# A change to a kernel

A Trainium2 kernel in raw Bass. Each change is traced through the code before it is run; then its result is given, and at the end why.

## The inputs

The reference program's inputs, by name, type and shape:

~~~text
x: float32 [32, 64, 1024]
itok_B_0_15: int32 [32]
itok_B_3_7: int32 [32]
L0_cond_weights: float32 [16, 64, 64]
L0_ffn_weight: float32 [1024, 1024]
L0_ffn_lora_A: float32 [8, 1024, 16]
L0_ffn_lora_B: float32 [8, 16, 1024]
L0_ffn_gw1: float32 [32, 1024]
L0_ffn_gb1: float32 [32]
L0_ffn_ln_gamma: float32 [32]
L0_ffn_ln_beta: float32 [32]
L0_ffn_gw2: float32 [8, 32]
L0_ffn_gb2: float32 [8]
L1_cond_weight: float32 [8, 1024, 1024]
L1_ffn_w_gate: float32 [2752, 1024]
L1_ffn_w_up: float32 [2752, 1024]
L1_ffn_w_down: float32 [1024, 2752]
~~~

## The kernel

This version passes the check below. Parts that the changes do not touch are left out, as marked.

~~~python
from contextlib import ExitStack
import concourse.bass as bass
from concourse import mybir
F32 = mybir.dt.float32
F16 = mybir.dt.float16
I8 = mybir.dt.int8
I32 = mybir.dt.int32
U8 = mybir.dt.uint8
ALU = mybir.AluOpType
ACT = mybir.ActivationFunctionType
X = mybir.AxisListType.X
ds = bass.ds
P = 128
NB, SEQ, D = 32, 64, 1024
NTOK = NB * SEQ
NT = NTOK // P
KC = D // P
H = D // 2
E, R, GH = 8, 16, 32
ER = E * R
CAPACITY = 3 * NTOK // E
NADP = 8
NSLOT = (NB + NADP) // 2
INNER = 2752
IC = (INNER + P - 1) // P
LAST = INNER - (IC - 1) * P
GRP = 512
NG = NTOK // GRP
TPG = GRP // P
READ_DUMMY, WRITE_DUMMY, SECOND_DUMMY = NB, NB + 2, NB + 3
ACT_COLS = (NB + 4) * SEQ
ACT_SCALE = 2.0 ** 4
WGT_SCALE = 2.0 ** 10
PROD = ACT_SCALE * WGT_SCALE
INTER_SCALE = 2.0 ** 6
LN_EPS = 1e-5
Q_EPS = 1e-5
NPIECE = 16
PIECE = INNER * D // P // NPIECE
F_PERM, F_COND, F_READ, F_WRITE, F_SECOND, F_RANK, F_ADP, F_CUM, F_USED = 0, 32, 64, 84, 104, 124, 144, 152, 160
NFIELD = 161
def build_program(nc, x, adapter_id, cond_id, cond_w, w0, lora_a, lora_b, gw1, gb1, ln_g, ln_b, gw2, gb2,
                  w1, w_gate, w_up, w_down, out):
    ctx = ExitStack()
    with ctx:
        def sb(name, shape, dt):
            return ctx.enter_context(nc.sbuf_tensor(name, shape, dt))
        def sem(name):
            return ctx.enter_context(nc.semaphore(name))
        w1t_dram = nc.dram_tensor("w1t_scratch", [NADP, KC, P, 2 * KC * P], F16, kind="Internal").ap()
        x1_dram = nc.dram_tensor("x1_scratch", [NTOK, D], F32, kind="Internal").ap()
        act_t = sb("act_t", [P, 2, KC, ACT_COLS], F16)
        region_q = sb("region_q", [P, 66 * 1024], U8)
# ... lines 54 to 56 left out
        def view(region, kb, dims, dt):
            n = 1
            for d in dims:
                n *= d
            at = int(kb * 1024)
            size = {F32: 4, I32: 4, F16: 2, I8: 1}[dt]
            v = region[:, at:at + n * size].bitcast(dt)
            names = "abcd"[:len(dims)]
            if len(dims) == 1:
                return v
            return v.rearrange(f"p ({' '.join(names)}) -> p {' '.join(names)}", **dict(zip(names, dims)))
        w_nat = [view(region_q, 4 * i, [D], F32) for i in range(4)]
        w_split = [view(region_q, 16 + 4 * i, [2, KC, P], F16) for i in range(4)]
        x_nat = [view(region_q, 32 + 4 * i, [D], F32) for i in range(2)]
        x1_nat = [view(region_q, 40 + 4 * i, [D], F32) for i in range(2)]
        mix_nat = [x_nat[0], x_nat[1], view(region_q, 48, [D], F32), view(region_q, 52, [D], F32)]
        gw1_nat = x1_nat[0]
        tmpw_t = view(region_q, 48, [2, NTOK], F16)
        lora_a_nat = view(region_q, 56, [KC, E, R], F32)
        lora_b_nat = x1_nat[1]
        lb = view(region_q, 60, [2, D], F16)
        gate_prod = view(region_q, 16, [NT // 2, E, GH], F32)
        w0_t = view(region_w, 0, [KC, 2, KC, P], F16)
        cond_bd = view(region_w, 32, [NT, P], F32)
        tmp = view(region_w, 40, [NT, ER + GH], F32)
        ag = view(region_w, 50, [2, KC, ER + GH], F16)
        tmpw = view(region_s, 0, [NT, E, R], F32)
        w1_t = region_w[:, :].bitcast(F16).rearrange("p (b o s k c) -> p b o s k c", b=2, o=KC, s=2, k=KC)
        z_nat = [view(region_q, 36 + 4 * i, [D], F32) for i in range(2)]
        stat_in = [view(region_q, 18 * i, [3, PIECE], F32) for i in range(2)]
        q_gate = view(region_q, 0, [KC, IC * P], I8)
        q_up = view(region_q, 22, [KC, IC * P], I8)
        q_down = view(region_q, 44, [IC, D], I8)
        inter = view(region_w, 0, [2, IC, GRP], F16)
        gate_s = [view(region_w, 44 + 2 * i, [GRP], F32) for i in range(2)]
        res = [view(region_w, 48 + 4 * i, [D], F32) for i in range(TPG)]
        wq_nat = [view(region_w, 48 + 4 * i, [D], F32) for i in range(3)]
        wide = [view(region_g, 2 * i, [D], F16) for i in range(4)]
        wq_early = [[view(region_q, 4 * i, [D], F32) for i in range(3)],
                    [view(region_q, 52 + 4 * i, [D], F32) for i in range(3)]]
        q16 = [view(region_s, 2 * i, [D], F16) for i in range(3)]
        le_mask = view(region_s, 6, [D], F16)
        ident = sb("ident", [P, P], F32)
        ident16 = sb("ident16", [P, P], F16)
        ones = sb("ones", [P, P], F32)
        g1b = sb("g1b", [P, GH], F32)
        lng = sb("lng", [P, GH], F32)
        lnb = sb("lnb", [P, GH], F32)
        g2w = view(region_q, 64, [E * GH], F32)
        g2b = sb("g2b", [P, E], F32)
        iota_i = sb("iota_i", [P, NB], I32)
        part_i = sb("part_i", [P, 1], I32)
        iota = sb("iota", [P, NB], F32)
        stat = sb("stat", [P, 3, NPIECE], F32)
        ssum = sb("ssum", [P, 4], F32)
        mean = sb("mean", [P, 4], F32)
        thr = sb("thr", [P, 4], F32)
        nthr = sb("nthr", [P, 4], F32)
        inter_c = sb("inter_c", [P, 1], F32)
        out_c = sb("out_c", [P, 1], F32)
        ixi = sb("ixi", [1, NFIELD], I32)
        ids_row_i = view(region_g, 0, [NB], I32)[0:NB]
# ... lines 119 to 122 left out
        ix_adp_r, ix_key_r, ix_tmp, ix_onehot, ix_adp_b, ix_lt, ix_le, ix_shift, ix_pair, ix_run, ix_upto = \
            [ix_rows[:, i, :] for i in range(11)]
        ix_pair, ix_run, ix_upto = ix_pair[:, 0:NSLOT], ix_run[:, 0:NADP], ix_upto[:, 0:NADP]
        ix_part, ix_adp, ix_cnd, ix_key, ix_rank, ix_adps, ix_adps1, ix_first, ix_since, ix_start, ix_new, \
            ix_before, ix_gm, ix_nxt, ix_used, ix_last = [ix_cols[:, i:i + 1] for i in range(16)]
        ix_v = [ix_cols[:, 16 + i:17 + i] for i in range(4)]
        hid = view(region_g, 2, [NT, GH], F32)
        hid2 = gate_prod[:, 0:2, :, :].rearrange("p a b c -> p (a b c)").rearrange("p (a b) -> p a b", a=NT)
        row = view(region_g, 4, [8, NT], F32)
        gts = view(region_g, 5, [6, NT, E], F32)
        cnt = sb("cnt", [P, 2, E], F32)
        okay = sb("okay", [P, 2, E], F32)
        pair = [ctx.enter_context(nc.psum_tensor(f"pair{i}", [P, D], F32)) for i in range(4)]
        ix_ps = pair[0]
        def bank16(i):
            return pair[i // 2][:, (i % 2) * H:(i % 2 + 1) * H].bitcast(F16)
        ids_loaded = sem("ids_loaded")
        small_loaded = sem("small_loaded")
        gw1_loaded = sem("gw1_loaded")
        lora_loaded = sem("lora_loaded")
        w_loaded = [sem(f"w_loaded{i}") for i in range(4)]
        mix_loaded = [sem(f"mix_loaded{i}") for i in range(4)]
        x_loaded = [sem(f"x_loaded{i}") for i in range(2)]
# ... lines 146 to 179 left out
        x1_stored = [sem(f"x1_stored{i}") for i in range(2)]
# ... lines 181 to 184 left out
        stat_step = sem("stat_step")
        mean_done = sem("mean_done")
        scales_ready = sem("scales_ready")
# ... lines 188 to 192 left out
        z_low = sem("z_low")
        wq_loaded = [sem(f"wq_loaded{i}") for i in range(3)]
        mask_ready = sem("mask_ready")
        zeroed = sem("zeroed")
        q_ready = sem("q_ready")
        q_transposed = sem("q_transposed")
        q_stored = sem("q_stored")
# ... lines 200 to 202 left out
        down_step = sem("down_step")
# ... lines 204 to 208 left out
        down_done = sem("down_done")
# ... lines 210 to 216 left out
        w1t_rows = w1t_dram.rearrange("a o p n -> (a o) p n")
        def loop(eng, start, end):
            return nc.Fori(start, end, engines=bass.OrderedEngineSet([eng.engine]), hint_back_edge=True)
        def wait_if(eng, sem, n):
            if not isinstance(n, int) or n > 0:
                eng.wait_ge(sem, n)
        def at(a, i):
            if isinstance(i, int):
                return a[:, i]
            names = "bcd"[:len(a.shape) - 2]
            return a[:, ds(i, 1)].rearrange(f"p x {' '.join(names)} -> p (x {names[0]}) {' '.join(names[1:])}")
        def widen_half(g, ic):
            return (ic + g) % 2
        def down_slot(g, c):
            return 2 * ((c % 4 // 2 + g) % 2) + c % 2
        def chunked(a):
            return a.rearrange("p (k c) -> p k c", k=KC)
        def field(eng, at, i, hi, least=0):
            return eng.value_load(ixi[0:1, ds(at + i, 1)], min_val=least, max_val=hi)
        NPREP0 = KC
        W0_PAIR = (3, 1, 0, 2)
        INDEX_ALL = 7
        def prep_slot(r1):
            return r1 % 2 if r1 < KC else r1 % 4
        def loads(t, q):
            return 16 * (2 + (KC // 2 if q < 2 else 0) + t - 1)
        def stores(t, q):
            return 16 * ((KC // 2 if q < 2 else 0) + t - 2)
        block = ctx.enter_context(nc.Block())
        @block.sync
        def _(sp):
            def load_w(rows, r, slot):
                wait_if(sp, w_transposed, r - 3)
                sp.dma_start(w_nat[slot], rows).then_inc(w_loaded[slot], 16)
            def load_pair(dst, done, t):
                b0 = field(sp, F_PERM, 2 * t, NB - 1)
                b1 = field(sp, F_PERM, 2 * t + 1, NB - 1)
                sp.dma_start(dst[0:SEQ, :], x_rows[ds(b0 * SEQ, SEQ), :]).then_inc(done, 16)
                sp.dma_start(dst[SEQ:P, :], x_rows[ds(b1 * SEQ, SEQ), :]).then_inc(done, 16)
            def load_mix(t, slot):
                wait_if(sp, y_done, t - 3)
                load_pair(mix_nat[slot], mix_loaded[slot], t)
                c0 = field(sp, F_COND, 2 * t, 15)
                c1 = field(sp, F_COND, 2 * t + 1, 15)
                sp.dma_start(at(cond_bd[0:SEQ], t)[:, 0:SEQ], cond_rows[ds(c0 * SEQ, SEQ), :])\
                  .then_inc(mix_loaded[slot], 16)
                sp.dma_start(at(cond_bd[SEQ:P], t)[:, SEQ:P], cond_rows[ds(c1 * SEQ, SEQ), :])\
                  .then_inc(mix_loaded[slot], 16)
            wd_view = w_down.rearrange("(t p) i -> p t i", p=P)
            def load_q(ic, place, again, last=False):
                n = LAST if last else P
                for kind, src in enumerate((w_gate, w_up)):
                    if again:
                        sp.wait_ge(q_ready, 3 * ic - 2 + kind)
                    sp.dma_start(place[kind][0:n, :], src[(IC - 1) * P:INNER, :] if last else src[ds(ic * P, P), :])\
                      .then_inc(wq_loaded[kind], 16)
                if again:
                    sp.wait_ge(q_ready, 3 * ic)
                sp.dma_start(place[2].rearrange("p (t i) -> p t i", t=KC)[:, :, 0:n],
                             wd_view[:, :, (IC - 1) * P:INNER] if last else wd_view[:, :, ds((ic - 1) * P + P, P)])\
                  .then_inc(wq_loaded[2], 16)
# ... lines 278 to 295 left out
            for dst, src in ((g1b[:, :], gb1), (lng[:, :], ln_g), (lnb[:, :], ln_b),
                             (g2w, gw2.rearrange("e h -> (e h)")), (g2b[:, :], gb2)):
                sp.dma_start(dst, src.partition_broadcast(P)).then_inc(small_loaded, 16)
            sp.wait_ge(index_ready, INDEX_ALL)
            row_0 = field(sp, F_ADP, 0, NADP - 1) * D
# ... lines 301 to 322 left out
            def load_rank(r):
                sp.dma_start(region_w[:, ((r + 1) % 2) * 32768:((r + 1) % 2 + 1) * 32768].bitcast(F16)
                             .rearrange("p (o n) -> p o n", o=KC),
                             w1t_dram[r].rearrange("o p n -> p o n")).then_inc(w1_loaded, 16)
# ... lines 327 to 332 left out
            for r in range(1, NADP):
                before = field(sp, F_CUM, r - 2, NSLOT, least=1) if r >= 2 else None
                with sp.If(used > r):
                    for s in range(4):
                        sp.wait_ge(w_stored[s], stores(2 * r + 2, s))
                    sp.wait_ge(w1_loaded, 16 * r)
                    if r >= 2:
                        sp.wait_ge(z_done, before)
                    load_rank(r)
            sp.wait_ge(z_done, NSLOT)
            load_q(0, wq_nat, False)
            with sp.Fori(1, IC - 1) as ic:
                load_q(ic, wq_nat, True)
            load_q(IC - 1, wq_nat, True, last=True)
            def load_res(m, slot):
                sp.dma_start(res[slot], x1_dram[ds(m * P, P), :]).then_inc(res_loaded[slot], 16)
            def store_out(m, slot):
                b0 = field(sp, F_PERM, 2 * m, NB - 1)
                b1 = field(sp, F_PERM, 2 * m + 1, NB - 1)
                sp.wait_ge(res_done, m + 1)
                sp.dma_start(out_rows[ds(b0 * SEQ, SEQ), :], res[slot][0:SEQ, :]).then_inc(out_stored[slot], 16)
                sp.dma_start(out_rows[ds(b1 * SEQ, SEQ), :], res[slot][SEQ:P, :]).then_inc(out_stored[slot], 16)
            sp.wait_ge(q_ready, 3 * IC)
            for s in range(2):
                sp.wait_ge(x1_stored[s], 16 * NT // 2)
            for s in range(TPG):
                load_res(s, s)
            for s in range(TPG):
                store_out(s, s)
            with sp.Fori(1, NG) as g:
                for s in range(TPG):
                    sp.wait_ge(out_stored[s], 32 * g)
                    load_res(TPG * g + s, s)
                for s in range(TPG):
                    store_out(TPG * g + s, s)
            for s in range(TPG):
                sp.wait_ge(out_stored[s], 32 * NG)
        @block.gpsimd
        def _(pool):
# ... lines 372 to 374 left out
            pool.memset(ident[:, :], 0.0).then_inc(consts_ready, 1)
            pool.memset(ident16[:, :], 0.0).then_inc(consts_ready, 1)
            pool.memset(cond_bd, 0.0).then_inc(consts_ready, 1)
            pool.wait_ge(consts_ready, 6)
# ... lines 379 to 382 left out
            def widen_up(g, ic, s):
                if g == 0:
                    pool.wait_ge(q_stored, 3 * ic + 2)
                pool.tensor_copy(chunked(wide[2 * widen_half(g, s) + 1]), q_up[:, :, ds(ic * P, P)])\
                    .then_inc(up_wide, 1)
            def low_inter(g, ic, s):
                pool.wait_ge(inter_high, g * IC + ic + 1)
                pool.tensor_tensor(at(inter[:, 1], ic), gate_s[s], at(inter[:, 0], ic), ALU.subtract)\
                    .then_inc(inter_low, 1)
            for g in range(NG):
                wait_if(pool, down_step, g * (IC - 2))
                widen_up(g, 0, 0)
                wait_if(pool, down_done, TPG * g)
                widen_up(g, 1, 1)
                with pool.Fori(0, IC // 2 - 1) as i:
# ... lines 398 to 404 left out
        def _(pe):
            def transpose8(dst, src, idn):
                for k in range(KC):
                    mm = pe.transpose(dst[:, k * P:(k + 1) * P], src[:, k * P:(k + 1) * P], idn[:, :])
                return mm
            def prep(r, slot, loads, p, free):
                pe.wait_ge(w_loaded[slot], loads)
                wait_if(pe, w_low, free)
                transpose8(pair[p], w_nat[slot], ident).then_inc(w_transposed, 1)
            def ix_sum(dst, lhs, rhs):
                return pe.matmul(dst, lhs, rhs, start=True, stop=True)
# ... lines 416 to 443 left out
            def mix(t, slot, s, loads):
                pe.wait_ge(mix_loaded[slot], loads)
                wait_if(pe, y_low, t - 1)
                for k in range(KC):
                    mm = pe.matmul(pair[s][:, k * P:(k + 1) * P], mix_nat[slot][:, k * P:(k + 1) * P],
                                   at(cond_bd, t), start=True, stop=True)
                mm.then_inc(y_done, 1)
            def gate(t, s):
                pe.wait_ge(y_low, t + 1)
                wait_if(pe, tmp_copied, t - 1)
                dst = pair[2][:, s * H:s * H + ER + GH]
                n = 0
                for k in range(KC):
                    for a, b in ((0, 0), (0, 1), (1, 0)):
                        mm = pe.matmul(dst, act_t[:, a, k, ds(t * P, P)], ag[:, b, k, :],
                                       start=(n == 0), stop=(n == 3 * KC - 1))
                        n += 1
                mm.then_inc(tmp_done, 1)
# ... lines 462 to 477 left out
            def main(t, s, q):
                if q == 0:
                    wait_if(pe, acc_released, t - 1)
                for k in (2 * q, 2 * q + 1):
                    for a, b in ((0, 0), (0, 1), (1, 0)):
                        for h in range(2):
                            pe.matmul(pair[s][:, h * H:(h + 1) * H], act_t[:, a, k, ds(t * P, P)],
                                      w0_t[:, 4 * h:4 * h + 4, b, k, :],
                                      start=(k == 0 and a + b == 0), stop=False)
            def lora(t, s):
                for a, b in ((0, 0), (0, 1), (1, 0)):
                    for h in range(2):
                        mm = pe.matmul(pair[s][:, h * H:(h + 1) * H], tmpw_t[:, a, ds(t * P, P)],
                                       lb[:, b, h * H:(h + 1) * H], start=False, stop=(a == 1))
                mm.then_inc(main_done, 1)
            def turn_x1(t, s):
                pe.wait_ge(acc_released, t + 1)
                wait_if(pe, x1_low, t)
                transpose8(pair[2], x1_nat[s], ident).then_inc(x1_transposed, 1)
# ... lines 497 to 501 left out
            pe.matmul(pair[3][:, 0:2 * E], ones[:, :], cnt[:, :, :].rearrange("p a b -> p (a b)"),
                      start=True, stop=True).then_inc(counted, 1)
            pe.wait_ge(tmpw_ready, 1)
            pe.wait_ge(tmp_copied, NT)
# ... lines 506 to 529 left out
            with loop(pe, 1, NT // 2) as i:
                layer0(i)
            def linear(k, s):
                rank = field(pe, F_RANK, k, NADP - 1)
                at = field(pe, F_READ, k, NB * SEQ)
                pe.wait_ge(w1_loaded, rank * 16 + 16)
                wait_if(pe, z_copied_a, k - 1)
                wait_if(pe, z_copied_v, k - 1)
                buf = (rank + 1) % 2
                n = 0
                for c in range(KC):
                    for a, b in ((0, 0), (0, 1), (1, 0)):
                        for h in range(2):
                            mm = pe.matmul(pair[s][:, h * H:(h + 1) * H], act_t[:, a, c, ds(at, P)],
                                           w1_t[:, ds(buf, 1), 4 * h:4 * h + 4, b, c, :].rearrange("p x o c -> p (x o) c"),
                                           start=(n == 0), stop=(n == 3 * KC - 1))
                        n += 1
                mm.then_inc(z_done, 1)
            def linear_t(k, s):
                pe.wait_ge(z_copied_a, k + 1)
                pe.wait_ge(z_copied_v, k + 1)
                pe.wait_ge(x1_low, NT) if isinstance(k, int) and k == 0 else wait_if(pe, z_low, k)
                transpose8(pair[2], z_nat[s], ident).then_inc(z_transposed, 1)
            pe.wait_ge(consts_ready, 9)
            def layer1(i):
                linear(2 * i + 1, 1)
                linear_t(2 * i, 0)
                linear(2 * i + 2, 0)
                linear_t(2 * i + 1, 1)
            pe.wait_ge(x1_low, 2)
            pe.wait_ge(acc_released, NT)
            linear(0, 0)
            turn_x1(NT - 1, 1)
            linear(1, 1)
            linear_t(0, 0)
            pe.wait_ge(x1_low, NT)
            linear(2, 0)
            linear_t(1, 1)
            with loop(pe, 1, NSLOT // 2 - 1) as i:
                layer1(i)
            linear(NSLOT - 1, 1)
            linear_t(NSLOT - 2, 0)
            linear_t(NSLOT - 1, 1)
            pe.wait_ge(stat_summed, 1)
            pe.matmul(pair[3][:, 0:3], ones[:, :], ssum[:, 0:3], start=True, stop=True).then_inc(mean_done, 1)
            def turn_q(ic, first=False):
                for kind in range(3):
                    pe.wait_ge(q_ready, 3 * ic + kind + 1)
                    if not first:
                        pe.wait_ge(q_stored, 3 * ic - 2 + kind)
                    transpose8(bank16(4 + kind), q16[kind], ident16).then_inc(q_transposed, 1)
            def gate_up(g, ic, s):
                n = g * IC + ic
                pe.wait_ge(gate_wide, n + 1)
                pe.wait_ge(up_wide, n + 1)
                wait_if(pe, prod_done, n - 1)
                half = widen_half(g, s)
                for w, dst in ((wide[2 * half], pair[0]), (wide[2 * half + 1], pair[1])):
                    for k in range(KC):
                        for a in range(2):
                            mm = pe.matmul(dst[:, s * H:(s + 1) * H], w[:, k * P:(k + 1) * P],
                                           act_t[:, a, k, g * GRP:(g + 1) * GRP],
                                           start=(k == 0 and a == 0), stop=(k == KC - 1 and a == 1))
                mm.then_inc(gu_done, 1)
            def down(ic, tt, slot):
                for a in range(2):
                    for h in range(2):
                        mm = pe.matmul(pair[tt][:, h * H:(h + 1) * H], at(inter[:, a], ic)[:, tt * P:(tt + 1) * P],
                                       wide[slot][:, h * H:(h + 1) * H],
                                       start=(isinstance(ic, int) and ic == 0 and a == 0),
                                       stop=(isinstance(ic, int) and ic == IC - 1 and a == 1))
                return mm
            def down_chunk(g, ic, c):
                pe.wait_ge(down_wide[c % 2], IC // 2 * g + (ic - c % 2) // 2 + 1)
                for tt in (2, 3, 0, 1):
                    if g > 0 and isinstance(ic, int) and ic == 0 and tt == 2:
                        pe.wait_ge(res_done, TPG * g)
                    if isinstance(ic, int) and ic == 0 and tt == 0:
                        pe.wait_ge(prod_done, IC * (g + 1))
                    mm = down(ic, tt, down_slot(g, c))
                mm.then_inc(down_step, 1)
            pe.wait_ge(scales_ready, 1)
            turn_q(0, first=True)
            pe.wait_ge(z_low, NSLOT)
            for g in range(NG):
                if g == 0:
                    for s in range(2):
                        turn_q(s + 1)
                        gate_up(0, s, s)
                    with loop(pe, 1, IC // 2 - 1) as i:
                        for s in range(2):
                            turn_q(2 * i + s + 1)
                            gate_up(0, 2 * i + s, s)
                    turn_q(IC - 1)
                    gate_up(0, IC - 2, 0)
                    gate_up(0, IC - 1, 1)
                    pe.wait_ge(q_stored, 3 * IC)
                else:
                    pe.wait_ge(res_done, TPG * (g - 1) + 2)
                    with loop(pe, 0, IC // 2) as i:
                        for s in range(2):
                            gate_up(g, 2 * i + s, s)
                pe.wait_ge(inter_low, IC * (g + 1) - 2)
                for c in range(4):
                    down_chunk(g, c, c)
                with loop(pe, 1, (IC - 2) // 4) as i:
                    for c in range(4):
                        down_chunk(g, 4 * i + c, c)
                for c in range(2):
                    pe.wait_ge(down_wide[c], IC // 2 * (g + 1))
                pe.wait_ge(inter_low, IC * (g + 1))
                for tt in range(TPG):
                    for c in range(2):
                        mm = down(IC - 2 + c, tt, down_slot(g, c))
                    mm.then_inc(down_done, 1)
        @block.scalar
        def _(act):
            def high(dst, src, scale):
                return act.activation(dst, src, ACT.Copy, scale=scale)
            ps8 = [p[:, :].rearrange("p (k c) -> p k c", k=KC) for p in pair]
# ... lines 650 to 658 left out
            def y_part(t, s):
                act.wait_ge(y_done, t + 1)
                high(act_t[:, 0, :, ds(t * P, P)], ps8[s], ACT_SCALE).then_inc(y_high, 1)
            def tmp_part(t, s):
                act.wait_ge(tmp_done, t + 1)
                high(at(tmp, t),
                     pair[2][:, s * H:s * H + ER + GH], 1.0 / PROD).then_inc(tmp_copied, 1)
            def w_part(r1, slot, before):
                act.wait_ge(w_transposed, NPREP0 + r1 + 1)
                wait_if(act, w_stored[slot], before)
                high(w_split[slot][:, 0], ps8[3], WGT_SCALE).then_inc(w_high, 1)
            def store_w(r1, slot):
                act.wait_ge(w_low, NPREP0 + r1 + 1)
                act.dma_start(w1t_rows[ds(r1, 1)].rearrange("a p n -> (a p) n"),
                              w_split[slot].rearrange("p s k c -> p (s k c)")).then_inc(w_stored[slot], 16)
# ... lines 674 to 699 left out
            def x1_part(t, s):
                act.wait_ge(x1_transposed, t + 1)
                high(act_t[:, 0, :, ds(t * P, P)], ps8[2], ACT_SCALE).then_inc(x1_high, 1)
                act.dma_start(x1_dram[ds(t * P, P), :], x1_nat[s]).then_inc(x1_stored[s], 16)
            def layer0(i):
                for s in range(2):
                    t = 2 * i + s
                    x1_part(t - 1, 1 - s)
                    used = field(act, F_USED, 0, NADP)
                    with act.If(used > i):
                        for q in range(4):
                            w_part(4 * t + q, q, stores(t, q))
                            if q > 0:
                                store_w(4 * t + q - 1, q - 1)
                        store_w(4 * t + 3, 3)
# ... lines 715 to 720 left out
            def load_piece(p, s):
                if not isinstance(p, int):
                    act.wait_ge(stat_done, p - 1)
                for w in range(3):
                    act.dma_start(stat_in[s][:, w, :], flat[w][:, ds(p * PIECE, PIECE)])\
                       .then_inc(stat_loaded[s], 16)
            def copy_z(k, s):
                act.wait_ge(z_done, k + 1)
                high(z_nat[s][:, 0:H], pair[s][:, 0:H], 1.0 / PROD).then_inc(z_copied_a, 1)
            def high_z(k):
                d0 = field(act, F_WRITE, k, WRITE_DUMMY * SEQ)
                d1 = field(act, F_SECOND, k, SECOND_DUMMY * SEQ)
                act.wait_ge(z_transposed, k + 1)
                high(act_t[:, 0, :, ds(d0, SEQ)], ps8[2][:, :, 0:SEQ], ACT_SCALE)
                high(act_t[:, 0, :, ds(d1, SEQ)], ps8[2][:, :, SEQ:P], ACT_SCALE).then_inc(z_high, 1)
            for s in range(2):
                act.wait_ge(w_stored[s], stores(2, s))
            used = field(act, F_USED, 0, NADP)
            for r in range(1, NADP):
                with act.If(used > r):
                    for s in range(4):
                        act.wait_ge(w_stored[s], stores(2 * r + 2, s))
            for s in range(2):
                act.wait_ge(x1_stored[s], 16 * NT // 2)
            load_piece(0, 0)
            load_piece(1, 1)
            copy_z(0, 0)
            def layer1(i, more):
                copy_z(2 * i + 1, 1)
                high_z(2 * i)
                if more:
                    load_piece(2 * i + 2, 0)
                copy_z(2 * i + 2, 0)
                high_z(2 * i + 1)
                if more:
                    load_piece(2 * i + 3, 1)
            with act.Fori(0, NPIECE // 2 - 1) as i:
                layer1(i, True)
            for i in range(NPIECE // 2 - 1, NSLOT // 2 - 1):
                layer1(i, False)
            copy_z(NSLOT - 1, 1)
            high_z(NSLOT - 2)
            high_z(NSLOT - 1)
            def store_q(ic):
                for kind in range(3):
                    act.wait_ge(q_transposed, 3 * ic + kind + 1)
                    src = bank16(4 + kind)
                    if kind < 2:
                        dst = (q_gate, q_up)[kind][:, :, ds(ic * P, P)]
                        src = src.rearrange("p (k c) -> p k c", k=KC)
                    else:
                        dst = at(q_down, ic)
                    act.activation(dst, src, ACT.Copy).then_inc(q_stored, 1)
            def inter_part(g, ic, s):
                n = g * IC + ic
                act.wait_ge(gu_done, n + 1)
                wait_if(act, inter_low, n - 1)
                act.activation(gate_s[s], pair[0][:, s * H:(s + 1) * H], ACT.Copy, scale=inter_c[:, 0:1])\
                   .then_inc(gate_scaled, 1)
                act.wait_ge(prod_done, n + 1)
                high(at(inter[:, 0], ic), gate_s[s], 1.0).then_inc(inter_high, 1)
            def widen_gate(g, ic, s):
                if g == 0:
                    act.wait_ge(q_stored, 3 * ic + 1)
                act.activation(chunked(wide[2 * widen_half(g, s)]), q_gate[:, :, ds((ic - 1) * P + P, P)], ACT.Copy)\
                   .then_inc(gate_wide, 1)
            def widen_down(g, ic, c):
                act.activation(wide[down_slot(g, c)], at(q_down, ic), ACT.Copy).then_inc(down_wide[0], 1)
            act.wait_ge(scales_ready, 1)
            store_q(0)
            for g in range(NG):
                wait_if(act, down_step, g * (IC - 2))
                widen_gate(g, 0, 0)
                if g == 0:
                    store_q(1)
                wait_if(act, down_done, TPG * g)
                widen_gate(g, 1, 1)
                inter_part(g, 0, 0)
                with act.Fori(0, IC // 2 - 1) as i:
                    for s in range(2):
                        ic = 2 * i + 1 + s
                        if g == 0:
                            store_q(ic + 1)
                        if g > 0:
                            act.wait_ge(gu_done, g * IC + ic)
                        widen_gate(g, ic + 1, s)
                        inter_part(g, ic, 1 - s)
                if g == 0:
                    act.wait_ge(q_stored, 3 * IC)
                widen_down(g, 0, 0)
                inter_part(g, IC - 1, 1)
                widen_down(g, 2, 2)
                with act.Fori(0, (IC - 6) // 4) as i:
                    for c in (0, 2):
                        act.wait_ge(down_step, g * (IC - 2) + 4 * i + c + 1)
                        widen_down(g, 4 * i + c + 4, c)
                act.wait_ge(down_step, g * (IC - 2) + IC - 5)
                widen_down(g, IC - 2, 0)
        @block.vector
        def _(v):
            ps8 = [p[:, :].rearrange("p (k c) -> p k c", k=KC) for p in pair]
            def low(dst, src, scale, hi):
                return v.scalar_tensor_tensor(out=dst, in0=src, scalar=scale, in1=hi,
                                              op0=ALU.mult, op1=ALU.subtract)
            step = [0]
            def then(instruction):
                step[0] += 1
                instruction.then_inc(index_step, 1)
                v.wait_ge(index_step, step[0])
            def compare(dst, row, column, op, scale=None):
                if scale is None:
                    return v.tensor_scalar(dst, row, column, None, op)
                return v.tensor_scalar(dst, row, column, scale, op, ALU.mult)
# ... lines 834 to 848 left out
            compare(ix_onehot, nums, ix_rank, ALU.is_equal).then_inc(index_sorted, 1)
            v.tensor_scalar(ix_lt, nums, ix_part, None, ALU.is_gt).then_inc(index_step, 1)
            v.tensor_scalar(ix_le, nums, ix_part, None, ALU.is_ge).then_inc(index_step, 1)
            v.tensor_scalar(ix_shift, nums, 1.0, ix_part, ALU.add, ALU.is_equal).then_inc(index_step, 1)
            step[0] += 3
# ... lines 854 to 863 left out
            then(v.tensor_scalar(ix_start, ix_start, -1.0, 1.0, ALU.mult, ALU.add))
            v.tensor_scalar(ix_new, ix_since, 0.0, None, ALU.is_equal).then_inc(index_sorted, 1)
            v.wait_ge(index_sum, 2)
            then(v.tensor_copy(ix_before, ix_ps[0:NB, 97:98]))
# ... lines 868 to 896 left out
            def low_y(t, s):
                v.wait_ge(y_high, t + 1)
                low(act_t[:, 1, :, ds(t * P, P)], ps8[s], ACT_SCALE, act_t[:, 0, :, ds(t * P, P)])\
                    .then_inc(y_low, 1)
            def low_w(r1, slot):
                v.wait_ge(w_high, NPREP0 + r1 + 1)
                low(w_split[slot][:, 1], ps8[3], WGT_SCALE, w_split[slot][:, 0]).then_inc(w_low, 1)
# ... lines 904 to 913 left out
            def gthen(instruction):
                count[0] += 1
                instruction.then_inc(gate_step, 1)
                v.wait_ge(gate_step, count[0])
            def per_channel(a, n=NT):
                return a.unsqueeze(1).broadcast_to([P, n, a.shape[1]])
            def per_token(a, n):
                return a.unsqueeze(2).broadcast_to([P, NT, n])
# ... lines 922 to 954 left out
            def choose(top, one):
                gthen(v.tensor_reduce(top, gt, X, ALU.max))
                gthen(v.tensor_tensor(is_top, gt, per_token(top, E), ALU.is_equal))
                gthen(v.scalar_tensor_tensor(out=gl, in0=is_top, scalar=-float(E), in1=per_channel(iota[:, 0:E]),
                                             op0=ALU.mult, op1=ALU.add))
                gthen(v.tensor_reduce(total, gl, X, ALU.min))
                gthen(v.tensor_tensor(one, gl, per_token(total, E), ALU.is_equal))
# ... lines 962 to 987 left out
            def residual(t, s):
                v.wait_ge(main_done, t + 1)
                v.wait_ge(x_loaded[s], 32 * (t // 2 + 1) if isinstance(t, int) else 16 * t + 32 - 16 * s)
                wait_if(v, x1_stored[s], 8 * (t - s))
                v.scalar_tensor_tensor(out=x1_nat[s], in0=pair[s][:, :], scalar=1.0 / PROD, in1=x_nat[s],
                                       op0=ALU.mult, op1=ALU.add).then_inc(acc_released, 1)
            def low_x1(t):
                v.wait_ge(x1_high, t + 1)
                low(act_t[:, 1, :, ds(t * P, P)], ps8[2], ACT_SCALE, act_t[:, 0, :, ds(t * P, P)])\
                    .then_inc(x1_low, 1)
# ... lines 998 to 1009 left out
            low_x1(NT - 1)
            def copy_z(k, s):
                v.wait_ge(z_done, k + 1)
                v.tensor_scalar(z_nat[s][:, H:D], pair[s][:, H:D], 1.0 / PROD, None, ALU.mult).then_inc(z_copied_v, 1)
            def low_z(k, last=False):
                d0 = field(v, F_WRITE, k, WRITE_DUMMY * SEQ)
                d1 = field(v, F_SECOND, k, SECOND_DUMMY * SEQ)
                v.wait_ge(z_high, k + 1)
                low(act_t[:, 1, :, ds(d0, SEQ)], ps8[2][:, :, 0:SEQ], ACT_SCALE, act_t[:, 0, :, ds(d0, SEQ)])
                low(act_t[:, 1, :, ds(d1, SEQ)], ps8[2][:, :, SEQ:P], ACT_SCALE, act_t[:, 0, :, ds(d1, SEQ)])\
                    .then_inc(z_low, 1)
            def sum_piece(i, s):
                v.wait_ge(stat_loaded[s], 48 * i + 48)
                v.tensor_reduce(stat[:, :, ds(2 * i + s, 1)].rearrange("p a b -> p (a b)"), stat_in[s], X, ALU.add,
                                apply_absolute_value=True).then_inc(stat_done, 1)
            def layer1(i, sums):
                copy_z(2 * i + 1, 1)
                low_z(2 * i)
                if sums:
                    sum_piece(i, 0)
                copy_z(2 * i + 2, 0)
                low_z(2 * i + 1)
                if sums:
                    sum_piece(i, 1)
            for s in range(2):
                v.wait_ge(x1_stored[s], 16 * NT // 2)
            copy_z(0, 0)
            with v.Fori(0, NPIECE // 2) as i:
                layer1(i, True)
            v.wait_ge(stat_done, NPIECE)
            v.tensor_reduce(ssum[:, 0:3], stat[:, :, :], X, ALU.add).then_inc(stat_summed, 1)
            for i in range(NPIECE // 2, NSLOT // 2 - 1):
                layer1(i, False)
            copy_z(NSLOT - 1, 1)
            low_z(NSLOT - 2)
            low_z(NSLOT - 1)
            v.wait_ge(mean_done, 1)
            v.tensor_scalar(mean[:, 0:3], pair[3][:, 0:3], 1.0 / (INNER * D), None, ALU.mult).then_inc(stat_step, 1)
            v.wait_ge(stat_step, 1)
            v.tensor_scalar(thr[:, 0:3], mean[:, 0:3], Q_EPS, 0.5, ALU.add, ALU.mult).then_inc(stat_step, 1)
            v.tensor_scalar(out_c[:, :], mean[:, 2:3], 1.0 / INTER_SCALE, None, ALU.mult).then_inc(stat_step, 1)
            v.scalar_tensor_tensor(out=inter_c[:, :], in0=mean[:, 0:1], scalar=INTER_SCALE / ACT_SCALE ** 2,
                                   in1=mean[:, 1:2], op0=ALU.mult, op1=ALU.mult).then_inc(stat_step, 1)
            v.wait_ge(stat_step, 4)
            v.tensor_scalar(nthr[:, 0:3], thr[:, 0:3], -1.0, None, ALU.mult).then_inc(scales_ready, 1)
            v.wait_ge(scales_ready, 1)
            def ternary(ic, n_load, last=False):
                for kind in range(3):
                    if not isinstance(ic, int) or ic > 0:
                        v.wait_ge(q_transposed, 3 * ic - 2 + kind)
                    if last and kind < 2:
                        v.memset(wq_nat[kind][LAST:P, :], 0.0).then_inc(zeroed, 1)
                    if last and kind == 2:
                        v.memset(wq_nat[2].rearrange("p (t i) -> p t i", t=KC)[:, :, LAST:P], 0.0).then_inc(zeroed, 1)
                    if last:
                        v.wait_ge(zeroed, kind + 1)
                    v.wait_ge(wq_loaded[kind], 16 * n_load)
                    if not isinstance(ic, int) or 3 * ic + kind > 0:
                        v.wait_ge(q_ready, 3 * ic + kind)
                    v.tensor_scalar(le_mask, wq_nat[kind], thr[:, kind:kind + 1], None, ALU.is_le).then_inc(mask_ready, 1)
                    v.wait_ge(mask_ready, 3 * ic + kind + 1)
                    v.scalar_tensor_tensor(out=q16[kind], in0=wq_nat[kind], scalar=nthr[:, kind:kind + 1], in1=le_mask,
                                           op0=ALU.is_ge, op1=ALU.subtract).then_inc(q_ready, 1)
            def product(n, s):
                v.wait_ge(gate_scaled, n + 1)
                v.tensor_tensor(gate_s[s], pair[1][:, s * H:(s + 1) * H], gate_s[s], ALU.mult).then_inc(prod_done, 1)
            def result(g, tt):
                v.wait_ge(down_done, TPG * g + tt + 1)
                v.wait_ge(res_loaded[tt], 16 * g + 16)
                v.scalar_tensor_tensor(out=res[tt], in0=pair[tt][:, :], scalar=out_c[:, 0:1], in1=res[tt],
                                       op0=ALU.mult, op1=ALU.add).then_inc(res_done, 1)
            def widen_down(g, ic, c):
                v.tensor_copy(wide[down_slot(g, c)], at(q_down, ic)).then_inc(down_wide[1], 1)
            def finish(g):
# ... lines 1084 to 1086 left out
                widen_down(g, 3, 3)
                with v.Fori(0, (IC - 6) // 4) as i:
                    for c in (1, 3):
                        v.wait_ge(down_step, g * (IC - 2) + 4 * i + c + 1)
                        widen_down(g, 4 * i + c + 4, c)
                v.wait_ge(down_step, g * (IC - 2) + IC - 4)
                widen_down(g, IC - 1, 1)
                for tt in range(TPG):
                    result(g, tt)
            ternary(0, 1)
            ternary(1, 2)
            with v.Fori(0, IC // 2 - 2) as i:
                for s in range(2):
                    ternary(2 * i + s + 2, 2 * i + s + 3)
                    product(2 * i + s, s)
            ternary(IC - 2, IC - 1)
            product(IC - 4, 0)
            ternary(IC - 1, IC, last=True)
            product(IC - 3, 1)
            product(IC - 2, 0)
            v.wait_ge(q_stored, 3 * IC)
            finish(0)
            for g in range(1, NG):
                with v.Fori(0, IC // 2 - 1) as i:
                    for s in range(2):
                        product(g * IC + 2 * i + s, s)
                product(g * IC + IC - 2, 0)
                finish(g)
_INS = ['x', 'itok_B_3_7', 'itok_B_0_15', 'L0_cond_weights', 'L0_ffn_weight', 'L0_ffn_lora_A', 'L0_ffn_lora_B',
        'L0_ffn_gw1', 'L0_ffn_gb1', 'L0_ffn_ln_gamma', 'L0_ffn_ln_beta', 'L0_ffn_gw2', 'L0_ffn_gb2',
        'L1_cond_weight', 'L1_ffn_w_gate', 'L1_ffn_w_up', 'L1_ffn_w_down']
def kernel(**inputs):
    import numpy as _np
    import concourse.bacc as _bacc
    from concourse import mybir as _mybir
    from concourse.bass_utils import run_bass_kernel_spmd as _run
    nc = _bacc.Bacc("TRN2", target_bir_lowering=False, num_devices=1, dynamic_dma_scratch_size=1024)
    arrays, args = {}, []
    for name in _INS:
        a = _np.ascontiguousarray(inputs[name])
        arrays[f"in_{name}"] = a
        args.append(nc.dram_tensor(f"in_{name}", a.shape, _mybir.dt.from_np(a.dtype), kind="ExternalInput").ap())
    args.append(nc.dram_tensor("out", (NB, SEQ, D), F32, kind="ExternalOutput").ap())
# ... lines 1130 to 1133 left out
~~~

## The check

Each version is built for the chip and then run in the instruction-level simulator with its race detector on. The run must end, and the outputs must be finite and agree with the reference within bounds. A version can fail by a data race, a semaphore race, a deadlock, NaN or inf, wrong values, a read of memory that it has not written, or a refusal by the build. The simulator fills memory that was never written with NaN and refuses most reads of bytes that still belong to an earlier tile. The race detector takes semaphore waits and drains, with what follows from them, as order. Queue order serves between TensorE's matmuls and transposes, except in the row-tile case below; on another engine it does not order a compute instruction's write after an earlier compute instruction's read, whatever the distance. It also counts as data races, when nothing orders them, two engines on one PSUM bank and 32-partition quadrant, reads included; two matmuls from different row tiles of one tiling mode into one bank and quadrant; and two Pool instructions in which different Q7 cores both read or both write the same 16 partitions, the cores being counted from each operand's start partition. A wait on an engine's compute instruction covers its earlier compute instructions. Most reads of SBUF or PSUM bytes last written under another tensor's name are refused, padding included.

## Change 1, to the kernel above

~~~diff
--- before.py
+++ after.py
@@ -82,7 +82,7 @@
         ag = view(region_w, 50, [2, KC, ER + GH], F16)
         tmpw = view(region_s, 0, [NT, E, R], F32)
         w1_t = region_w[:, :].bitcast(F16).rearrange("p (b o s k c) -> p b o s k c", b=2, o=KC, s=2, k=KC)
-        z_nat = [view(region_q, 36 + 4 * i, [D], F32) for i in range(2)]
+        z_nat = [view(region_q, 58 + 4 * i, [D], F32) for i in range(2)]
         stat_in = [view(region_q, 18 * i, [3, PIECE], F32) for i in range(2)]
         q_gate = view(region_q, 0, [KC, IC * P], I8)
         q_up = view(region_q, 22, [KC, IC * P], I8)
@@ -92,8 +92,7 @@
         res = [view(region_w, 48 + 4 * i, [D], F32) for i in range(TPG)]
         wq_nat = [view(region_w, 48 + 4 * i, [D], F32) for i in range(3)]
         wide = [view(region_g, 2 * i, [D], F16) for i in range(4)]
-        wq_early = [[view(region_q, 4 * i, [D], F32) for i in range(3)],
-                    [view(region_q, 52 + 4 * i, [D], F32) for i in range(3)]]
+        wq_early = [view(region_q, 46 + 4 * i, [D], F32) for i in range(3)]
         q16 = [view(region_s, 2 * i, [D], F16) for i in range(3)]
         le_mask = view(region_s, 6, [D], F16)
         ident = sb("ident", [P, P], F32)
@@ -133,6 +132,8 @@
         cnt = sb("cnt", [P, 2, E], F32)
         okay = sb("okay", [P, 2, E], F32)
         pair = [ctx.enter_context(nc.psum_tensor(f"pair{i}", [P, D], F32)) for i in range(4)]
+        def q_bank(ic, kind):
+            return bank16((6, 7, 6 if isinstance(ic, int) and ic < 2 else 4)[kind])
         ix_ps = pair[0]
         def bank16(i):
             return pair[i // 2][:, (i % 2) * H:(i % 2 + 1) * H].bitcast(F16)
@@ -339,9 +340,11 @@
                     if r >= 2:
                         sp.wait_ge(z_done, before)
                     load_rank(r)
+            load_q(0, wq_early, False)
+            load_q(1, wq_early, True)
             sp.wait_ge(z_done, NSLOT)
-            load_q(0, wq_nat, False)
-            with sp.Fori(1, IC - 1) as ic:
+            load_q(2, wq_nat, False)
+            with sp.Fori(3, IC - 1) as ic:
                 load_q(ic, wq_nat, True)
             load_q(IC - 1, wq_nat, True, last=True)
             def load_res(m, slot):
@@ -565,19 +568,31 @@
             pe.wait_ge(x1_low, NT)
             linear(2, 0)
             linear_t(1, 1)
-            with loop(pe, 1, NSLOT // 2 - 1) as i:
+            with loop(pe, 1, NSLOT // 2 - 2) as i:
                 layer1(i)
-            linear(NSLOT - 1, 1)
-            linear_t(NSLOT - 2, 0)
-            linear_t(NSLOT - 1, 1)
+            def turn_q(ic, kinds=(0, 1, 2)):
+                for kind in kinds:
+                    pe.wait_ge(q_ready, 3 * ic + kind + 1)
+                    if isinstance(ic, int) and ic < 2 and kind == 2:
+                        pe.wait_ge(q_stored, 3 * ic + 1)
+                    elif isinstance(ic, int) and 0 < ic <= 2 and kind == 0:
+                        pe.wait_ge(q_stored, 3 * ic)
+                    elif not isinstance(ic, int) or ic > 0:
+                        pe.wait_ge(q_stored, 3 * ic - 2 + kind)
+                    transpose8(q_bank(ic, kind), q16[kind], ident16).then_inc(q_transposed, 1)
+            linear(NSLOT - 3, 1)
             pe.wait_ge(stat_summed, 1)
             pe.matmul(pair[3][:, 0:3], ones[:, :], ssum[:, 0:3], start=True, stop=True).then_inc(mean_done, 1)
-            def turn_q(ic, first=False):
-                for kind in range(3):
-                    pe.wait_ge(q_ready, 3 * ic + kind + 1)
-                    if not first:
-                        pe.wait_ge(q_stored, 3 * ic - 2 + kind)
-                    transpose8(bank16(4 + kind), q16[kind], ident16).then_inc(q_transposed, 1)
+            linear_t(NSLOT - 4, 0)
+            linear(NSLOT - 2, 0)
+            turn_q(0, (0, 1))
+            linear_t(NSLOT - 3, 1)
+            turn_q(0, (2,))
+            linear(NSLOT - 1, 1)
+            turn_q(1, (0, 1))
+            linear_t(NSLOT - 2, 0)
+            turn_q(1, (2,))
+            linear_t(NSLOT - 1, 1)
             def gate_up(g, ic, s):
                 n = g * IC + ic
                 pe.wait_ge(gate_wide, n + 1)
@@ -608,14 +623,12 @@
                         pe.wait_ge(prod_done, IC * (g + 1))
                     mm = down(ic, tt, down_slot(g, c))
                 mm.then_inc(down_step, 1)
-            pe.wait_ge(scales_ready, 1)
-            turn_q(0, first=True)
-            pe.wait_ge(z_low, NSLOT)
             for g in range(NG):
                 if g == 0:
-                    for s in range(2):
-                        turn_q(s + 1)
-                        gate_up(0, s, s)
+                    gate_up(0, 0, 0)
+                    pe.wait_ge(z_low, NSLOT)
+                    turn_q(2)
+                    gate_up(0, 1, 1)
                     with loop(pe, 1, IC // 2 - 1) as i:
                         for s in range(2):
                             turn_q(2 * i + s + 1)
@@ -740,8 +753,6 @@
                 with act.If(used > r):
                     for s in range(4):
                         act.wait_ge(w_stored[s], stores(2 * r + 2, s))
-            for s in range(2):
-                act.wait_ge(x1_stored[s], 16 * NT // 2)
             load_piece(0, 0)
             load_piece(1, 1)
             copy_z(0, 0)
@@ -756,15 +767,11 @@
                     load_piece(2 * i + 3, 1)
             with act.Fori(0, NPIECE // 2 - 1) as i:
                 layer1(i, True)
-            for i in range(NPIECE // 2 - 1, NSLOT // 2 - 1):
-                layer1(i, False)
-            copy_z(NSLOT - 1, 1)
-            high_z(NSLOT - 2)
-            high_z(NSLOT - 1)
-            def store_q(ic):
-                for kind in range(3):
+            layer1(NPIECE // 2 - 1, False)
+            def store_q(ic, kinds=(0, 1, 2)):
+                for kind in kinds:
                     act.wait_ge(q_transposed, 3 * ic + kind + 1)
-                    src = bank16(4 + kind)
+                    src = q_bank(ic, kind)
                     if kind < 2:
                         dst = (q_gate, q_up)[kind][:, :, ds(ic * P, P)]
                         src = src.rearrange("p (k c) -> p k c", k=KC)
@@ -786,15 +793,28 @@
                    .then_inc(gate_wide, 1)
             def widen_down(g, ic, c):
                 act.activation(wide[down_slot(g, c)], at(q_down, ic), ACT.Copy).then_inc(down_wide[0], 1)
+            copy_z(NSLOT - 3, 1)
+            high_z(NSLOT - 4)
+            copy_z(NSLOT - 2, 0)
+            for s in range(2):
+                act.wait_ge(x1_stored[s], 16 * NT // 2)
             act.wait_ge(scales_ready, 1)
-            store_q(0)
+            store_q(0, (0, 1))
+            high_z(NSLOT - 3)
+            store_q(0, (2,))
+            widen_gate(0, 0, 0)
+            copy_z(NSLOT - 1, 1)
+            store_q(1, (0, 1))
+            high_z(NSLOT - 2)
+            store_q(1, (2,))
+            high_z(NSLOT - 1)
+            widen_gate(0, 1, 1)
             for g in range(NG):
-                wait_if(act, down_step, g * (IC - 2))
-                widen_gate(g, 0, 0)
-                if g == 0:
-                    store_q(1)
-                wait_if(act, down_done, TPG * g)
-                widen_gate(g, 1, 1)
+                if g > 0:
+                    act.wait_ge(down_step, g * (IC - 2))
+                    widen_gate(g, 0, 0)
+                    act.wait_ge(down_done, TPG * g)
+                    widen_gate(g, 1, 1)
                 inter_part(g, 0, 0)
                 with act.Fori(0, IC // 2 - 1) as i:
                     for s in range(2):
@@ -1031,44 +1051,28 @@
                 low_z(2 * i + 1)
                 if sums:
                     sum_piece(i, 1)
-            for s in range(2):
-                v.wait_ge(x1_stored[s], 16 * NT // 2)
             copy_z(0, 0)
             with v.Fori(0, NPIECE // 2) as i:
                 layer1(i, True)
             v.wait_ge(stat_done, NPIECE)
             v.tensor_reduce(ssum[:, 0:3], stat[:, :, :], X, ALU.add).then_inc(stat_summed, 1)
-            for i in range(NPIECE // 2, NSLOT // 2 - 1):
-                layer1(i, False)
-            copy_z(NSLOT - 1, 1)
-            low_z(NSLOT - 2)
-            low_z(NSLOT - 1)
-            v.wait_ge(mean_done, 1)
-            v.tensor_scalar(mean[:, 0:3], pair[3][:, 0:3], 1.0 / (INNER * D), None, ALU.mult).then_inc(stat_step, 1)
-            v.wait_ge(stat_step, 1)
-            v.tensor_scalar(thr[:, 0:3], mean[:, 0:3], Q_EPS, 0.5, ALU.add, ALU.mult).then_inc(stat_step, 1)
-            v.tensor_scalar(out_c[:, :], mean[:, 2:3], 1.0 / INTER_SCALE, None, ALU.mult).then_inc(stat_step, 1)
-            v.scalar_tensor_tensor(out=inter_c[:, :], in0=mean[:, 0:1], scalar=INTER_SCALE / ACT_SCALE ** 2,
-                                   in1=mean[:, 1:2], op0=ALU.mult, op1=ALU.mult).then_inc(stat_step, 1)
-            v.wait_ge(stat_step, 4)
-            v.tensor_scalar(nthr[:, 0:3], thr[:, 0:3], -1.0, None, ALU.mult).then_inc(scales_ready, 1)
-            v.wait_ge(scales_ready, 1)
             def ternary(ic, n_load, last=False):
+                place = wq_early if isinstance(ic, int) and ic < 2 else wq_nat
                 for kind in range(3):
                     if not isinstance(ic, int) or ic > 0:
                         v.wait_ge(q_transposed, 3 * ic - 2 + kind)
                     if last and kind < 2:
-                        v.memset(wq_nat[kind][LAST:P, :], 0.0).then_inc(zeroed, 1)
+                        v.memset(place[kind][LAST:P, :], 0.0).then_inc(zeroed, 1)
                     if last and kind == 2:
-                        v.memset(wq_nat[2].rearrange("p (t i) -> p t i", t=KC)[:, :, LAST:P], 0.0).then_inc(zeroed, 1)
+                        v.memset(chunked(place[2])[:, :, LAST:P], 0.0).then_inc(zeroed, 1)
                     if last:
                         v.wait_ge(zeroed, kind + 1)
                     v.wait_ge(wq_loaded[kind], 16 * n_load)
                     if not isinstance(ic, int) or 3 * ic + kind > 0:
                         v.wait_ge(q_ready, 3 * ic + kind)
-                    v.tensor_scalar(le_mask, wq_nat[kind], thr[:, kind:kind + 1], None, ALU.is_le).then_inc(mask_ready, 1)
+                    v.tensor_scalar(le_mask, place[kind], thr[:, kind:kind + 1], None, ALU.is_le).then_inc(mask_ready, 1)
                     v.wait_ge(mask_ready, 3 * ic + kind + 1)
-                    v.scalar_tensor_tensor(out=q16[kind], in0=wq_nat[kind], scalar=nthr[:, kind:kind + 1], in1=le_mask,
+                    v.scalar_tensor_tensor(out=q16[kind], in0=place[kind], scalar=nthr[:, kind:kind + 1], in1=le_mask,
                                            op0=ALU.is_ge, op1=ALU.subtract).then_inc(q_ready, 1)
             def product(n, s):
                 v.wait_ge(gate_scaled, n + 1)
@@ -1093,8 +1097,25 @@
                 widen_down(g, IC - 1, 1)
                 for tt in range(TPG):
                     result(g, tt)
+            copy_z(NSLOT - 3, 1)
+            low_z(NSLOT - 4)
+            v.wait_ge(mean_done, 1)
+            v.tensor_scalar(mean[:, 0:3], pair[3][:, 0:3], 1.0 / (INNER * D), None, ALU.mult).then_inc(stat_step, 1)
+            v.wait_ge(stat_step, 1)
+            v.tensor_scalar(thr[:, 0:3], mean[:, 0:3], Q_EPS, 0.5, ALU.add, ALU.mult).then_inc(stat_step, 1)
+            v.tensor_scalar(out_c[:, :], mean[:, 2:3], 1.0 / INTER_SCALE, None, ALU.mult).then_inc(stat_step, 1)
+            v.scalar_tensor_tensor(out=inter_c[:, :], in0=mean[:, 0:1], scalar=INTER_SCALE / ACT_SCALE ** 2,
+                                   in1=mean[:, 1:2], op0=ALU.mult, op1=ALU.mult).then_inc(stat_step, 1)
+            v.wait_ge(stat_step, 4)
+            v.tensor_scalar(nthr[:, 0:3], thr[:, 0:3], -1.0, None, ALU.mult).then_inc(scales_ready, 1)
+            v.wait_ge(scales_ready, 1)
             ternary(0, 1)
+            copy_z(NSLOT - 2, 0)
+            low_z(NSLOT - 3)
             ternary(1, 2)
+            copy_z(NSLOT - 1, 1)
+            low_z(NSLOT - 2)
+            low_z(NSLOT - 1)
             with v.Fori(0, IC // 2 - 2) as i:
                 for s in range(2):
                     ternary(2 * i + s + 2, 2 * i + s + 3)
~~~

### Trace

1. The hunks, in order.
 - `z_nat` moves from 36..44 KiB to 58..66 KiB of region_q.
 - `wq_early` becomes three 4 KiB tiles at 46, 50 and 54 KiB.
 - `q_bank` puts kinds 0/1/2 in banks 6/7/4, with kind 2 in bank 6 for integer ic < 2.
 - SP loads ternary chunks 0 and 1 into `wq_early` before `z_done` reaches NSLOT, and chunk 2 into `wq_nat`.
 - PE interleaves `turn_q(0)`, `turn_q(1)` and the mean matmul with the last `linear`/`linear_t` calls, and issues `gate_up(0, 0, 0)` before `z_low` NSLOT.
 - ACT loses its early `x1_stored` waits (they move down, before `scales_ready`) and interleaves `store_q` and `widen_gate` with its z work.
 - Vector loses its `x1_stored` waits, picks `place` in `ternary`, and moves the statistics up.

2. Banks. NSLOT = 20. The mean matmul writes bank 6; Vector reads it before `scales_ready`, and `turn_q(0)` kind 0 waits `q_ready` 1, which follows. Kind 1 goes to bank 7. Kind 2 of chunk 0 reuses bank 6 after `q_stored` 1. Chunk 1 kind 0 (bank 6) waits 3, kind 1 (bank 7) waits 2, kind 2 (bank 6) waits 4. Chunk 2 kind 0 waits 6, which is the store of chunk 1 kind 2; its kind 2 uses bank 4 (`pair[2]`) after `z_low` 20. From chunk 3 on, waits 3·ic−2+kind fit three separate banks. The banks close.

3. Can the new order hang? PE `linear(17)` needs 16 z copies. `linear_t(16)` needs 17 copies and z_low 16. `linear(18)` needs 17 copies, and Vector's loop ends with copy 16. Vector then does copy 17, low 16, waits `mean_done` (already issued on PE) and runs `ternary(0)`, fed by `load_q(0)`. That load sits behind a last rank wait of at most `z_done` 18, since at least two ranks come after it, and `linear(17)` supplies it. `ternary(1)` needs `q_transposed` 3 at its last kind, from `turn_q(0, (2,))`, which needs z_low 17 (low 16, done) and `q_stored` 1. Low 17 needs `high_z(17)`, which ACT issues after `store_q(0, (0, 1))`. `linear(19)` needs 18 copies, present. `linear_t(18)` needs 19 copies and z_low 18; Vector gives both before or just after `ternary(1)`, whose remaining needs are met earlier. No cycle.

4. `gate_up(0, 0, 0)` before all of z_low: it reads act_t columns 0..511 and writes the first halves of `pair[0]` and `pair[1]`. `linear_t(19)` waited for both copies at 20 and z_low 19, so only slot 19's act_t write is open. The printed names suggest sorted positions with dummy columns from NB·SEQ, which puts slot 19 far beyond column 511; the index lines that decide it are left out. The PSUM side is closed by the copy waits.

5. `z_nat` at 58..66 overlaps `lora_a_nat` (56..60), `lb` (60..64) and `g2w` (64..65). The last `lb` readers are PE `lora` matmuls before `linear(0, 0)`, and `copy_z` waits `z_done`; the Trainium skill's TensorE page states that matmuls complete in program order. `g2w` and `lora_a_nat` are consumed before layer 0's products exist. `z_nat` no longer touches `x1_nat` at 40..48, so the removed waits are not needed for `z_nat` itself.

6. What else leaned on the removed waits? `wq_early[0]` covers 46..50, while `x1_nat[1]` covers 44..48, so 46..48 is shared. The last reader of `x1_nat[1]` by DMA is ACT's `act.dma_start(x1_dram[...], x1_nat[s]).then_inc(x1_stored[s], 16)` for t = 15, bringing `x1_stored[1]` to 128. The question is what orders `load_q(0, wq_early, False)` after it.
 - Vector's `residual` waits at most 8·14 = 112, which covers only seven stores.
 - ACT's wait for 128 now stands after `copy_z(NSLOT - 2, 0)`; Vector's is gone.
 - SP's own printed `x1_stored` wait comes after `q_ready` 3·IC, much later.
 - SP's rank loop waits `w_stored`, `w1_loaded` and `z_done` of a cumulative count. `z_done` now carries PE's history, and through `z_copied_a` ACT's issue of the store, but not its completion. Before the change ACT waited 128 ahead of `copy_z(0, 0)`.
 The Trainium skill's DMA page says that only the full completion increment shows a transfer has finished, and that DMAs on different rings have no mutual order. On the printed lines this is an unordered DMA read against a DMA write. Part of SP (lines 301 to 322 and 327 to 332) is left out; the later explicit SP wait for the same 128 speaks against an earlier one there.

7. The other bytes of `wq_early`: `tmpw_t` 48..56 is read by `lora` on PE before `linear(0, 0)`; a `z_done` wait covers that when used is at least 3. PE's `turn_x1(NT - 1, 1)` read of `x1_nat[1]` precedes `linear(1, 1)`, so `z_done` 2 or more covers it. `q_down` chunks 0 and 1 end at 46, clear of `wq_early`; chunk 2 at 46 is stored after `q_transposed`, after `ternary(1)` read its source.

8. Semaphore `wq_loaded[kind]`. `load_q(1, wq_early, True)` issues kind 0 after `q_ready` 1. `load_q(2, wq_nat, False)` has no `q_ready` wait, only `z_done` 20. `linear(19)` needs `q_ready` 3 through `turn_q(0, (2,))` but nothing of `ternary(1)`. So both loads of one kind can be in flight while Vector waits for 32: increments of the third can help meet it. The skill's DMA page warns of exactly two in-flight DMAs sharing a semaphore. This is a second fault, met at `ternary(1)`, later than the load of step 6.

9. Data in `wq_nat` itself: 48..60 KiB of region_w is the rank buffer 1, and `z_done` 20 ends its PE reads. Loop trips start at 3 with `q_ready` 7, the kind 0 ternary of chunk 2; that fits.

10. Weighing: the banks, the PE order and the hang question close. Two faults stay open: the write to 46..48 KiB unordered with the last x1 store, on every schedule in terms of waits, and the shared `wq_loaded` count. The write comes earlier in the run, so the forecast is a data race, with the semaphore race as the runner-up.

Verdict before the run: it fails with a data race (chance of passing: 8 in 100).

### Result

The version failed with a semaphore race.

~~~text
SemaphoreRace: SP (I-1298) increments semaphore 167:wq_loaded0 from 32 to 48 and is not ordered after DVE (I-11013)'s wait for it >= 32, which can be met by SP (I-1292) (incremented it to 32) and also by this update: on hardware the wait may pass after either.
~~~

## Trying a fix

Step 8 found this fault. SP I-1298 is `load_q(2, wq_nat, False)` kind 0, taking wq_loaded0 from 32 to 48; DVE I-11013 is the >= 32 wait of `ternary(1, 2)`. The repair here orders every kind's third load after that wait, as `again=True` does with `q_ready` 4, 5, 6.

~~~diff
--- before.py
+++ after.py
@@ -344,5 +344,5 @@
             load_q(1, wq_early, True)
             sp.wait_ge(z_done, NSLOT)
-            load_q(2, wq_nat, False)
+            load_q(2, wq_nat, True)
             with sp.Fori(3, IC - 1) as ic:
                 load_q(ic, wq_nat, True)
~~~

Each `q_ready` count 4, 5, 6 comes from `ternary(1)` after its wait for 32 on the same kind, so all three increments to 48 are ordered. `ternary(1)` needs only the first two loads, so no cycle arises. The overlap at 46..48 KiB from step 6 remains a risk, but its load runs earlier than I-1298 and drew no report, so an order in the left-out lines is likely. Chance of passing: 85 in 100.

The patched version passed the check.

The run confirms that `load_q(2, wq_nat, True)` removes the reported race and that no other fault stops this check; the patched version was not run on a chip. It cures the fault: each kind's third load now follows `ternary(1)`'s wait. Given up is the freedom to issue those loads before `ternary(1)` ends on their kinds. The forecast put the order for 46..48 KiB in left-out lines. Printed lines give one, as told below, whenever the rank loop's last `z_done` wait counts at least 5.

## Why change 1 failed

The deciding rule is that an increment which a wait does not count must be ordered after that wait, or after the increments that the wait counted. It comes from the message, and the Trainium skill's DMA page agrees: two DMAs in flight on one semaphore can let a wait pass early, as observed on trn2. A chip could then read chunk 1 before it has fully landed; not run here.

Before the change, False was used for chunk 0 alone. Every later load waited for `q_ready`, which the ternary of the previous chunk raises after its own wait.

The trace in hindsight. Step 8 had the real fault and its numbers. Step 10 ranked it below step 6.

Step 6 called the `x1_nat[1]`/`wq_early[0]` overlap at 46..48 KiB unordered, and step 10 made that hold "on every schedule in terms of waits". Step 6 had itself noted that part of SP is left out, then argued that SP's later `x1_stored` wait "speaks against an earlier one there". That is inference, not tracing. The patched version keeps the same tiles and every wait ahead of `load_q(0, wq_early, False)`, and it passes. The check thus reports no race on that pair.

Step 6 also missed an order in the printed lines. ACT issues `load_piece(0, 0)` on its own queue after the last x1 store, and both span 128 partitions, so by the skill's DMA page both use all 16 engines. Within one ring a later packet's write comes after an earlier packet's read, so once `stat_loaded[0]` reaches 48 the store has read `x1_nat[1]`. Vector waits for that in `sum_piece(0, 0)`, ahead of `copy_z(2, 0)`, and `linear(4, 0)` waits `z_copied_v` 3. A `z_done` wait for 5 or more therefore orders SP's load after the store's reads, without the store's own completion. The claim of no order on the printed lines, and step 10's "on every schedule", are false where the rank loop's last `z_done` wait counts that far. Its count comes from index data that is not printed, and with `used` of 2 or less that loop has no such wait.

Step 8 needed only printed lines: the `again` argument, `ternary(1, 2)` and the waits of `linear`. Ranking a fully printed fault above one that hangs on left-out lines would have given the right verdict.

Step 7 covered two of its overlaps, `tmpw_t` and `x1_nat[1]`, only under conditions, `used` of at least 3 and `z_done` of 2 or more, and step 10 did not carry those open cases on.

To carry over. When prefetch loads are moved ahead of a loop, check for each load sharing a semaphore that the consumer's previous wait on it, or the completion of the loads which that wait counts, precedes the next increment. A wait on another semaphore, such as `z_done`, serves only if it implies one of the two.
